# Layernorm, cumulative linear attention and gated feed-forward network with Hadamard-folded weights

A Trainium2 kernel in Tile, and a series of changes to it. Each change is traced through the code, then its result is given.

The kernel takes the sequences two at a time and applies layernorm, a linear attention whose key-value products are summed along the tokens, and a gated feed-forward network whose Hadamard transforms are folded into its weights. Large products are split into seven block products, P1 to P7, which TensorE accumulates in PSUM banks of the tags `px`, `py` and `pz` and which VectorE and ScalarE combine. Instructions are traced through `agenda`: `at` files a step at a place, and `advance` runs the steps of a span in order of place, so one weight's products interleave with the preparation of the next weights. In the first pass most weights are loaded into four `wpool` slots, folded or encoded, and stored in DRAM; later passes stream them back, with `get_w` keeping two weights ahead. Tile derives the semaphore waits between conflicting accesses from the order in which the accesses are traced.

## The inputs

The reference program's inputs, by name, type and shape:

~~~text
L0_attn_x: float32 [8, 512, 512]
L0_attn_Wq: float32 [512, 512]
L0_attn_bq: float32 [512]
L0_attn_Wk: float32 [512, 512]
L0_attn_bk: float32 [512]
L0_attn_Wv: float32 [512, 512]
L0_attn_bv: float32 [512]
L0_attn_Wo: float32 [512, 512]
L0_attn_bo: float32 [512]
L0_ffn_SU_ug: float32 [512]
L0_ffn_SU_dp: float32 [2048]
L0_ffn_Wscale_ug: float32 [4096]
L0_ffn_Wscale_dp: float32 [512]
L0_ffn_W_up: float32 [2048, 512]
L0_ffn_W_gate: float32 [2048, 512]
L0_ffn_W_down: float32 [512, 2048]
~~~

## The kernel

This version passes the check below.

~~~python
from contextlib import ExitStack, contextmanager
import concourse.bass as bass
import concourse.tile as tile
from concourse import mybir
from concourse.masks import make_identity
from concourse._compat import with_exitstack
F32 = mybir.dt.float32
AF = mybir.ActivationFunctionType
ALU = mybir.AluOpType
PSUM = bass.MemoryType.PSUM
DRAM = bass.MemoryType.DRAM
P1, P2, P7, P3, P4, P5, P6 = range(7)
@with_exitstack
def kernel_body(
    ctx: ExitStack,
    tc: tile.TileContext,
    x: bass.AP,
    wq_t: bass.AP,
    wk_t: bass.AP,
    wv_t: bass.AP,
    wo_t: bass.AP,
    wup_t: bass.AP,
    wgate_t: bass.AP,
    wdown_t: bass.AP,
    cols: bass.AP,
    bo: bass.AP,
    wscale_dp: bass.AP,
    out: bass.AP,
):
    nc = tc.nc
    P = 128
    B, L, D = x.shape
    FF = wup_t.shape[1]
    KD = D // P
    NT = L // P
    NF = FF // P
    NG = NF // 2
    NU = NG // 2
    H = L // 2
    EPS = 1e-5
    QSCALE = 32 ** -0.5
    const = ctx.enter_context(tc.tile_pool(name="const", bufs=1))
    xop = ctx.enter_context(tc.tile_pool(name="xop", bufs=1))
    hop = ctx.enter_context(tc.tile_pool(name="hop", bufs=2))
    wpool = ctx.enter_context(tc.tile_pool(name="wpool", bufs=4))
    xin = ctx.enter_context(tc.tile_pool(name="xin", bufs=1))
    t8 = ctx.enter_context(tc.tile_pool(name="t8", bufs=6))
    snap = ctx.enter_context(tc.tile_pool(name="snap", bufs=6))
    small = ctx.enter_context(tc.tile_pool(name="small", bufs=2))
    ps = ctx.enter_context(tc.tile_pool(name="ps", bufs=2, space=PSUM))
    dram = ctx.enter_context(tc.tile_pool(name="dram", bufs=1, space=DRAM))
    @contextmanager
    def background(behind=150):
        at = tc.cur_priority
        tc.cur_priority = at + behind
        yield
        tc.cur_priority = at
    cols_sb = const.tile([P, cols.shape[1]], F32, tag="cols", name="cols_sb")
    offs = {}
    at = 0
    for name, n in (
        ("bq", KD), ("bk", KD), ("bv", KD), ("su_ug", KD),
        ("su_dp", NF), ("w_up", NF), ("w_gate", NF),
    ):
        offs[name] = at
        at += n
    def col(name, i, n=1):
        return cols_sb[:, offs[name] + i : offs[name] + i + n]
    bo_r = const.tile([P, D], F32, tag="bo_r", name="bo_r")
    wsc_r = const.tile([P, P], F32, tag="wsc_r", name="wsc_r")
    ident = const.tile([P, P], F32, tag="ident", name="ident")
    had = const.tile([P, P], F32, tag="had", name="had")
    ones = const.tile([P, 1], F32, tag="ones", name="ones")
    su_ug = const.tile([P, KD], F32, tag="su_ug", name="su_ug")
    su_dp = const.tile([P, NF], F32, tag="su_dp", name="su_dp")
    def load_x(b, t=None, parts=1):
        if t is None:
            t = xin.tile([P, 3, 7, P], F32, tag="x", name=f"x_{b}")
            t = t.rearrange("p c s e -> p (c s e)")[:, : NT * D].rearrange("p (n d) -> p n d", n=NT)
        n = NT // parts
        for i in range(0, NT, n):
            nc.sync.dma_start(
                t[:, i : i + n], x[b, i * P : (i + n) * P, :].rearrange("(n p) d -> p n d", p=P)
            )
        return t
    def layernorm(b, xt, parts=1):
        n = NT // parts
        for i in range(0, NT, n):
            mv = small.tile([P, n, 2], F32, tag="mv", name=f"mv_{b}_{i}")
            for t in range(n):
                st = small.tile([P, 6], F32, tag="st", name=f"st_{b}_{i}_{t}")
                nc.vector.bn_stats(st, xt[:, i + t, :])
                nc.vector.bn_aggr(mv[:, t, :], st)
            rstd = small.tile([P, n], F32, tag="rstd", name=f"rstd_{b}_{i}")
            nc.vector.tensor_scalar(rstd, mv[:, :, 1], EPS, None, ALU.add)
            nc.scalar.activation(rstd, rstd, AF.Sqrt)
            nc.vector.reciprocal(rstd, rstd)
            for t in range(n):
                nc.vector.tensor_scalar(
                    xt[:, i + t, :], xt[:, i + t, :], mv[:, t, 0:1], rstd[:, t : t + 1],
                    ALU.subtract, ALU.mult,
                )
    def transposed(b, xt, xo):
        s = b % 2
        for t in range(NT):
            pt = ps.tile([P, KD, P], F32, tag="t", name=f"pt_{b}_{t}")
            for c in range(KD):
                nc.tensor.transpose(pt[:, c, :], xt[:, t, c * P : (c + 1) * P], ident)
            q = 2 * (t // 2)
            o = xo[:, :, q : q + 2, t % 2 * P : t % 2 * P + P]
            if s == 0:
                nc.scalar.copy(o[:, P1 : P2 + 1], pt.rearrange("p (h j) t -> p h j t", h=2))
            else:
                b12, b22 = pt[:, 0:2], pt[:, 2:4]
                nc.scalar.copy(o[:, P3], b22)
                nc.vector.tensor_tensor(o[:, P5], b12, o[:, P1], ALU.subtract)
                nc.vector.tensor_tensor(o[:, P6], b22, o[:, P5], ALU.subtract)
                nc.vector.tensor_tensor(o[:, P7], o[:, P3], b12, ALU.subtract)
        if s == 1:
            o = xo[:, :, 0:4]
            nc.vector.tensor_tensor(o[:, P4], o[:, P2], o[:, P6], ALU.subtract)
    def inner_tokens(xo):
        nc.vector.tensor_tensor(xo[:, :, P5], xo[:, :, P7], xo[:, :, P1], ALU.subtract)
        nc.vector.tensor_tensor(xo[:, :, P6], xo[:, :, P3], xo[:, :, P5], ALU.subtract)
        nc.vector.tensor_tensor(xo[:, :, P4], xo[:, :, P2], xo[:, :, P6], ALU.subtract)
    def inner_t3(xo, factors):
        for i in factors:
            nc.vector.tensor_tensor(xo[:, i, P7], xo[:, i, P3], xo[:, i, P7], ALU.subtract)
    def encode_tokens(eng, o):
        eng.tensor_tensor(o[..., P5, :], o[..., P7, :], o[..., P1, :], ALU.subtract)
        eng.tensor_tensor(o[..., P6, :], o[..., P3, :], o[..., P5, :], ALU.subtract)
        eng.tensor_tensor(o[..., P4, :], o[..., P2, :], o[..., P6, :], ALU.subtract)
        eng.tensor_tensor(o[..., P7, :], o[..., P3, :], o[..., P7, :], ALU.subtract)
    def encode_weights(eng, w):
        w = w.rearrange("p j s e -> p s j e") if len(w.shape) == 4 else w
        eng.tensor_tensor(w[:, P5], w[:, P7], w[:, P4], ALU.add)
        eng.tensor_tensor(w[:, P6], w[:, P5], w[:, P1], ALU.subtract)
        eng.tensor_tensor(w[:, P3], w[:, P2], w[:, P6], ALU.subtract)
        eng.tensor_tensor(w[:, P7], w[:, P1], w[:, P7], ALU.subtract)
    kept = {}
    inner = {}
    def new_w(name):
        return wpool.tile([P, 2, 7, P], F32, tag="w", name=f"w_{name}")
    def keep_w(name, w):
        d = dram.tile([P, 2 * 7 * P], F32, tag=f"d_{name}", name=f"d_{name}")
        nc.sync.dma_start(d, w.rearrange("p j s e -> p (j s e)"))
        kept[name] = d
        return w
    def stream_w(name):
        w = new_w("%s_%s" % (name[0], name[1] if type(name[1]) is int else "%d_%d" % name[1]))
        if name[0] == "gu":
            u, i = name[1]
            nc.sync.dma_start(w, inner[u][:, i])
        elif name[0] == "down":
            h, i = name[1]
            w = by_factor(w, 4)
            nc.sync.dma_start(w, wd[h][:, i])
        else:
            nc.sync.dma_start(flat(w), kept["%s_%d" % name])
            if name[0] == "o":
                w = by_factor(w)
        return w
    def raw_w(name, src, n0, dn, step, c0, dc):
        w = new_w(name)
        for a in range(2):
            tiles = src[:, c0 + a * dc : c0 + a * dc + P].rearrange("(n p) e -> p n e", p=P)
            for b in range(2):
                n = n0 + b * dn
                place = (P1, P2, P7, P4)[2 * a + b]
                nc.sync.dma_start(w[:, :, place, :], tiles[:, n : n + step + 1 : step])
        return w
    def flat(w):
        return w.rearrange("p j s e -> p (j s e)")
    def by_factor(w, n=1):
        w = flat(w) if len(w.shape) == 4 else w
        w = w[:, : 7 * n * 2 * P] if n == 1 else w[:, : n * 2 * P]
        return w.rearrange("p (s e) -> p s e", e=2 * P)
    def rows_w(w, src, n0, dn):
        for a in range(2):
            for b in range(2):
                n = n0 + b * dn
                nc.sync.dma_start(
                    w[:, (P1, P2, P7, P4)[2 * a + b]], src[n * P : (n + 1) * P, a * 2 * P : (a + 1) * 2 * P]
                )
    wd = [dram.tile([P, 7, 4, 2 * P], F32, tag=f"d_down_{h}", name=f"d_down_{h}") for h in range(2)]
    def down_w(u, j):
        t = t8.tile([P, 2, 7, P], F32, tag="t", name=f"wd_{u}_{j}")
        w = by_factor(t)
        rows_w(w, wd_f, u + NU * j, NG)
        def encode():
            encode_weights(nc.vector, w)
            nc.sync.dma_start(wd[u // 2][:, :, 2 * (u % 2) + j], w)
        at(8, encode)
    def inner_w(m, u, w0, w1):
        if u not in inner:
            inner[u] = dram.tile([P, 7, 2, 7, P], F32, tag=f"d_gu_{u}", name=f"d_gu_{u}")
        d = inner[u][:, :, ("gate", "up").index(m)]
        def store(c, t):
            nc.sync.dma_start(d[:, :, c, :], t)
        store(P1, w0[:, 0])
        store(P2, w0[:, 1])
        store(P4, w1[:, 1])
        t = xin.tile([P, 3, 7, P], F32, tag="x", name=f"s_{m}_{u}")
        nc.vector.tensor_tensor(t[:, 0], w1[:, 0], w1[:, 1], ALU.add)
        store(P5, t[:, 0])
        nc.vector.tensor_tensor(t[:, 1], t[:, 0], w0[:, 0], ALU.subtract)
        store(P6, t[:, 1])
        nc.vector.tensor_tensor(t[:, 2], w0[:, 1], t[:, 1], ALU.subtract)
        store(P3, t[:, 2])
        def s3():
            with background():
                nc.vector.tensor_tensor(t[:, 0], w0[:, 0], w1[:, 0], ALU.subtract)
                store(P7, t[:, 0])
        at(7, s3)
    agenda = []
    now = [0, 0]
    def at(place, fn):
        agenda.append((now[0] + place, now[1], fn))
        now[1] += 1
    def advance(n):
        end = now[0] + n
        while agenda and min(agenda)[0] < end:
            step = min(agenda, key=lambda e: e[:2])
            agenda.remove(step)
            now[0] = max(now[0], step[0])
            step[2]()
        now[0] = end
    def drain():
        advance(max([0] + [e[0] + 1 - now[0] for e in agenda]))
    def bank(tag, name, n):
        return ps.tile([P, n, L // n], F32, tag=tag, bufs={"px": 3, "py": 1, "pz": 2}[tag], name=f"{tag}_{name}")
    def group(name, ws, rhs, dst, then, bias=(None, None)):
        n = len(ws)
        u = n
        def product(p, i, first):
            for k in range(n):
                r = rhs(k, i)
                nc.tensor.matmul(
                    p.rearrange("p a t -> p (a t)") if len(r.shape) == 2 else p, ws[k][:, i, :], r,
                    start=(first and k == 0), stop=(k == n - 1), skip_group_check=True,
                )
        def snapshot(what, i):
            s = snap.tile([P, L], F32, tag="s", name=f"{what}_{name}")
            b = bias[min(i, 1)]
            p = px.rearrange("p a t -> p (a t)")
            if b is None:
                nc.scalar.copy(s, p)
            else:
                nc.scalar.activation(s, p, AF.Identity, bias=b)
            return s
        def output(i, s, p):
            nc.vector.tensor_tensor(dst[i], s, p.rearrange("p a t -> p (a t)"), ALU.add)
        px, py, pz = (bank(t, name, 2) for t in ("px", "py", "pz"))
        sums = {}
        def p1():
            product(px, P1, True)
            sums["a"] = snapshot("sa", 0)
        def p2():
            product(py, P2, True)
            output(0, sums["a"], py)
        def p6():
            product(px, P6, False)
            sums["b"] = snapshot("sb", 1)
        def p7():
            product(pz, P7, True)
        def p5():
            product(px, P5, False)
            sums["c"] = snapshot("sc", 2)
            output(2, sums["c"], pz)
        def p3():
            product(px, P3, False)
        def p4():
            product(pz, P4, False)
            output(1, sums["b"], pz)
            then(px.rearrange("p a t -> p (a t)"))
        at(0, p1)
        at(u, p2)
        at(3 * u, p6)
        at(5 * u, p7)
        at(6 * u, p5)
        at(9 * u, p3)
        at(11 * u, p4)
        advance(7 * u)
        between()
    def token_groups(name, n, tok, wts, dst, add=None, early=None, done=None):
        px, py, pz = {}, {}, {}
        sums, ws = {}, {}
        def product(p, i, g, first, ks=None):
            if i not in ws:
                ws[i] = wts(i)
            for k in ks or range(n):
                t = tok(k, i)
                for c in range(2):
                    nc.tensor.matmul(
                        p[:, c], t[:, (2 * g + c) * P : (2 * g + c + 1) * P], ws[i](k),
                        start=(first and k == 0 and c == 0), stop=(k == n - 1), skip_group_check=True,
                    )
        def read(what, o, a, s, g):
            if o is None:
                o = snap.tile([P, 2, 2 * P], F32, tag="s", name=f"{what}_{name}_{g}")
            if add is None:
                nc.scalar.copy(o, px[g])
            else:
                nc.vector.tensor_tensor(o, px[g], add(a, s, g), ALU.add)
            return o
        def output(o, p, a, s, g):
            nc.vector.tensor_tensor(dst(a, s, g), o, p, ALU.add)
            if done:
                done(a, s, g)
        def p1(g, ks=None):
            if g not in px:
                px[g] = bank("px", f"{name}_{g}", 2)
            product(px[g], P1, g, True, ks)
            if ks is None or n - 1 in ks:
                sums["a", g] = read("sa", None, 0, 0, g)
        def p7(g, ks=None):
            if g not in pz:
                pz[g] = bank("pz", f"{name}_{g}", 2)
            product(pz[g], P7, g, True, ks)
        def p2(g):
            py[g] = bank("py", f"{name}_{g}", 2)
            product(py[g], P2, g, True)
            output(sums["a", g], py[g], 0, 0, g)
        def p6(g):
            product(px[g], P6, g, False)
            sums["b", g] = read("sb", None, 1, 0, g)
        def p5(g):
            product(px[g], P5, g, False)
            s = read("sc", None, 1, 1, g)
            output(s, pz[g], 1, 1, g)
        def p3(g):
            product(px[g], P3, g, False)
            read("", dst(0, 1, g), 0, 1, g)
            if done:
                done(0, 1, g)
        def p4(g):
            product(pz[g], P4, g, False)
            output(sums["b", g], pz[g], 1, 0, g)
        steps = [(p, g) for p in (p1, p7) for g in range(2)]
        place = 0
        if early:
            a, b = range(early), range(early, n)
            for p, g in steps:
                at(place, lambda p=p, g=g: p(g, a))
                place += early
            place = max([place] + [e[0] - now[0] for e in agenda])
            for p, g in steps:
                at(place, lambda p=p, g=g: p(g, b))
                place += n - early
            steps = []
        steps += [(p2, 0), (p6, 0), (p2, 1), (p6, 1)]
        steps += [(p, g) for p in (p5, p3, p4) for g in range(2)]
        for p, g in steps:
            at(place, lambda p=p, g=g: p(g))
            place += n
        advance(place)
        between()
    def block_product(name, w, x, out, add, done):
        px, py, pz = (bank(t, name, 2) for t in ("px", "py", "pz"))
        sums = {}
        def product(p, i, first):
            for lane in range(2):
                nc.tensor.matmul(
                    p[:, lane], w[:, lane, i, :], x[:, i, :],
                    start=(first and lane == 0), stop=True, skip_group_check=True,
                )
        def read(what, m, q):
            s = snap.tile([P, 2, H], F32, tag="s", name=f"{what}_{name}")
            if add is None:
                nc.scalar.copy(s, px)
            else:
                nc.vector.tensor_tensor(s, px, add[:, m, :, q], ALU.add)
            return s
        def p1():
            product(px, P1, True)
            sums["a"] = read("sa", 0, 0)
        def p2():
            product(py, P2, True)
            nc.vector.tensor_tensor(out[:, 0, :, 0], sums["a"], py, ALU.add)
        def p7():
            product(pz, P7, True)
        def p6():
            product(px, P6, False)
            sums["b"] = read("sb", 1, 0)
        def p5():
            product(px, P5, False)
            sums["c"] = read("sc", 1, 1)
            nc.vector.tensor_tensor(out[:, 1, :, 1], sums["c"], pz, ALU.add)
        def p3():
            product(px, P3, False)
            if add is None:
                nc.scalar.copy(out[:, 0, :, 1], px)
            else:
                nc.vector.tensor_tensor(out[:, 0, :, 1], px, add[:, 0, :, 1], ALU.add)
        def p4():
            product(pz, P4, False)
            nc.vector.tensor_tensor(out[:, 1, :, 0], sums["b"], pz, ALU.add)
            if done:
                done()
        for place, fn in ((0, p1), (2, p2), (3, p7), (4, p6), (8, p5), (12, p3), (13, p4)):
            at(place, fn)
        advance(7)
    def x_rhs(xo):
        return lambda k, i: xo[:, i, k : k + 3 : 2, :]
    def attention(p, xo, get_w):
        co = hop.tile([P, 2, 7, L], F32, tag="h", name=f"co_{p}")
        def project(m, g, then):
            w = get_w(m, g)
            r = t8.tile([P, 2, 2, L], F32, tag="t", name=f"{m}_{p}_{g}")
            b = (col("b" + m, g), col("b" + m, g + 2))
            def whole(px):
                nc.scalar.activation(r[:, 0, 1], px, AF.Identity, bias=b[0])
                then(r)
            group(
                f"{m}_{p}_{g}", [w[:, 0], w[:, 1]], x_rhs(xo),
                (r[:, 0, 0], r[:, 1, 0], r[:, 1, 1]), whole, b,
            )
        def elu_plus_one(r, name):
            neg = t8.tile([P, 2, 2, L], F32, tag="t", name=f"neg_{name}")
            for h in range(2):
                nc.scalar.activation(neg[:, h], r[:, h], AF.Relu, scale=-1.0)
                nc.scalar.activation(neg[:, h], neg[:, h], AF.Exp, scale=-1.0)
                nc.vector.scalar_tensor_tensor(r[:, h], r[:, h], 1.0, neg[:, h], ALU.add, ALU.max)
        def heads(g):
            phi = {}
            def with_k(k):
                phi["k"] = k
                elu_plus_one(k, f"k_{p}_{g}")
            def with_v(v):
                k = phi["k"]
                for h in range(2):
                    nc.gpsimd.tensor_tensor(v[:, h], v[:, h], k[:, h], ALU.mult)
                    for s in range(2):
                        nc.vector.tensor_tensor_scan(
                            k[:, h, s], ones.to_broadcast([P, L]), v[:, h, s], 0.0, ALU.mult, ALU.add
                        )
            def with_q(q):
                k = phi["k"]
                elu_plus_one(q, f"q_{p}_{g}")
                for h in range(2):
                    nc.vector.scalar_tensor_tensor(
                        co[:, g, h : h + 3 : 2, :], k[:, h], QSCALE, q[:, h], ALU.mult, ALU.mult
                    )
                encode_tokens(nc.gpsimd, co[:, g])
            project("k", g, with_k)
            project("v", g, with_v)
            project("q", g, with_q)
        for g in range(2):
            heads(g)
        return co
    def put_by(name, t):
        d = dram.tile([P, NT * D], F32, tag=f"d_{name}", name=f"d_{name}")
        nc.sync.dma_start(d, t.rearrange("p n d -> p (n d)"))
        kept[name] = d
    def fetch(name):
        t = t8.tile([P, NT, D], F32, tag="t", name=name)
        nc.sync.dma_start(t.rearrange("p n d -> p (n d)"), kept[name])
        return t
    def block(t, a, g):
        return t[:, 2 * g : 2 * g + 2, a * 2 * P : (a + 1) * 2 * P]
    def project_out(p, co, get_w):
        ws = [get_w("o", k) for k in range(2)]
        r = [t8.tile([P, NT, D], F32, tag="t", name=f"o_{p}_{s}") for s in range(2)]
        def bias(a, s, g):
            return bo_r[:, a * 2 * P : (a + 1) * 2 * P].unsqueeze(1).to_broadcast([P, 2, 2 * P])
        token_groups(
            f"o_{p}", 2, lambda k, i: co[:, k, i, :], lambda i: lambda k: ws[k][:, i],
            lambda a, s, g: block(r[s], a, g), bias,
        )
        for s in range(2):
            put_by(f"s_{p}_{s}", r[s])
    def gate(p, f, xo, get_w):
        w = get_w("gate", f)
        g = t8.tile([P, 2, 2, L], F32, tag="t", name=f"g_{p}_{f}")
        def with_gate(px):
            nc.scalar.activation(g[:, 0, 0], g[:, 0, 0], AF.Silu, scale=col("w_gate", f))
            nc.scalar.activation(g[:, 0, 1], px, AF.Silu, scale=col("w_gate", f))
            nc.scalar.activation(g[:, 1], g[:, 1], AF.Silu, scale=col("w_gate", f + NG))
        group(
            f"gate_{p}_{f}", [w[:, 0], w[:, 1]], x_rhs(xo),
            (g[:, 0, 0], g[:, 1, 0], g[:, 1, 1]), with_gate,
        )
        return g
    def up(p, f, g, xo, ho, get_w):
        w = get_w("up", f)
        r = t8.tile([P, 2, 2, L], F32, tag="t", name=f"u_{p}_{f}")
        def with_up(px):
            nc.gpsimd.tensor_tensor(ho[:, P1], g[:, 0, 0], r[:, 0, 0], ALU.mult)
            nc.vector.tensor_tensor(ho[:, P7], g[:, 0, 1], px, ALU.mult)
            nc.gpsimd.tensor_tensor(ho[:, P2 : P3 + 1 : 2], g[:, 1], r[:, 1], ALU.mult)
            encode_tokens(nc.gpsimd, ho)
        group(
            f"up_{p}_{f}", [w[:, 0], w[:, 1]], x_rhs(xo),
            (r[:, 0, 0], r[:, 1, 0], r[:, 1, 1]), with_up,
        )
    def hidden_unit(p, u, xo, ho, get_w, last):
        def new(name):
            return t8.tile([P, 2, 2, 2, H], F32, tag="t", name=f"{name}_{p}_{u}")
        def outer(i, out, add=None, done=None):
            w = get_w("gu", (u, i))
            block_product(f"gu_{p}_{u}_{i}", w, xo[:, i], out, add, done)
        def whole(t, lane):
            return t[:, :, lane].rearrange("p m q t -> p m (q t)")
        def sub(eng, c, a, b):
            eng.tensor_tensor(ho[:, :, c], ho[:, :, a], ho[:, :, b], ALU.subtract)
        def gated(t, a, s, eng):
            g = whole(t, 0)
            for m in range(2):
                nc.scalar.activation(g[:, m], g[:, m], AF.Silu, scale=col("w_gate", u + m * NU + a * NG))
            eng.tensor_tensor(ho[:, :, (P1, P7, P2, P3)[2 * a + s]], g, whole(t, 1), ALU.mult)
        eng = nc.vector if last else nc.gpsimd
        ra, rv, ru1 = new("a"), new("v"), new("u1")
        rest = {}
        def with_u1():
            rest["u3"] = r = new("u3")
            for m in range(2):
                nc.gpsimd.tensor_tensor(r[:, m], ru1[:, m], rv[:, m], ALU.add)
        def with_r():
            for m in range(2):
                nc.gpsimd.tensor_tensor(rv[:, m], rv[:, m], rr[:, m], ALU.add)
            gated(rv, 1, 1, nc.gpsimd)
        def with_c12():
            gated(rest["u3"], 0, 1, eng)
            sub(eng, P5, P7, P1)
            sub(eng, P6, P3, P5)
            sub(eng, P7, P3, P7)
        def with_c21():
            gated(ru1, 1, 0, eng)
            sub(eng, P4, P2, P6)
        outer(P1, ra)
        outer(P5, rv)
        outer(P6, ru1, ra, with_u1)
        outer(P2, ra, ra, lambda: gated(ra, 0, 0, nc.gpsimd))
        rr = new("r")
        outer(P7, rr, ru1, with_r)
        while "u3" not in rest:
            advance(1)
        outer(P3, rest["u3"], rest["u3"], with_c12)
        outer(P4, ru1, rr, with_c21)
    def down(p, half, hos, get_w, ds=None, ss=None, ys=None):
        if half == 0:
            ds = [t8.tile([P, NT, D], F32, tag="t", name=f"dn_{p}_{s}") for s in range(2)]
        parts = {}
        def gated(a, s, g):
            d, r, y = (block(t[s], a, g) for t in (ds, ss, ys))
            nc.scalar.activation(d, d, AF.Silu)
            last = p == B // 2 - 1 and (a, s) == (1, 0)
            (nc.vector if last else nc.gpsimd).tensor_tensor(r, r, d, ALU.mult)
            nc.vector.tensor_tensor(y, y, r, ALU.add)
            parts[s, g] = parts.get((s, g), 0) + 1
            if parts[s, g] == 2:
                nc.sync.dma_start(
                    out[2 * p + s, 2 * g * P : (2 * g + 2) * P].rearrange("(n p) d -> p n d", p=P),
                    ys[s][:, 2 * g : 2 * g + 2],
                )
        def wts(i):
            w = get_w("down", (half, i))
            return lambda k: w[:, k]
        def at_ds(a, s, g):
            return block(ds[s], a, g)
        token_groups(
            f"dn_{p}_{half}", 4, lambda k, i: hos[k // 2][:, k % 2, i, :], wts, at_ds,
            at_ds if half else None, 3 if p == 0 else 2, gated if half else None,
        )
        if half == 0:
            for s in range(2):
                put_by(f"d_{p}_{s}", ds[s])
    def load_y(p, s):
        y = t8.tile([P, NT, D], F32, tag="t", name=f"y_{p}_{s}")
        nc.sync.dma_start(y, x[2 * p + s].rearrange("(n p) d -> p n d", p=P))
        return y
    def butterfly(eng, dst, src, h):
        s = src.rearrange("p (a t h) e -> p a t (h e)", t=2, h=h)
        d = dst.rearrange("p (a t h) e -> p a t (h e)", t=2, h=h)
        eng.tensor_tensor(d[:, :, 0], s[:, :, 0], s[:, :, 1], ALU.add)
        eng.tensor_tensor(d[:, :, 1], s[:, :, 0], s[:, :, 1], ALU.subtract)
    def folded_w(name, src, f):
        w = raw_w(f"{name}_{f}", src, 0, 2, 1, f * P, NG * P)
        places = (slice(P1, P7 + 1, 2), slice(P2, P4 + 1, 3))
        rs = []
        def butterflies():
            t = t8.tile([P, 2, 2, 2, 2, P], F32, tag="t", name=f"r_{name}_{f}")
            r2, r = t[:, 0], t[:, 1]
            rs.append(r)
            a, b = (w[:, :, place, :] for place in places)
            nc.vector.tensor_tensor(r2[:, 0], a, b, ALU.add)
            nc.vector.tensor_tensor(r2[:, 1], a, b, ALU.subtract)
            nc.vector.tensor_tensor(r[:, :, 0], r2[:, :, 0], r2[:, :, 1], ALU.add)
            nc.vector.tensor_tensor(r[:, :, 1], r2[:, :, 0], r2[:, :, 1], ALU.subtract)
        def fold():
            for b in range(2):
                p = ps.tile([P, 2, 2, P], F32, tag="t", name=f"pw_{name}_{f}_{b}")
                tc.keep_in_program_order(
                    nc.tensor.matmul(
                        p.rearrange("p j a e -> p (j a e)"), had,
                        rs[0][:, b].rearrange("p j a e -> p (j a e)"), start=True, stop=True,
                    )
                )
                for j in range(2):
                    nc.scalar.activation(
                        w[:, j, places[b], :], p[:, j], AF.Copy, scale=su_ug[:, 2 * b + j : 2 * b + j + 1]
                    )
            encode_weights(nc.vector, w)
            folded[name, f] = w
            if f >= NU:
                with background():
                    inner_w(name, f - NU, folded[name, f - NU], w)
        return w, [(10, butterflies), (5, fold)]
    folded = {}
    wd_f = dram.tile([FF, D], F32, tag="wd_f", name="wd_f")
    def butterflies_down(o, rs):
        r, r2 = rs[:, o % 2], rs[:, 2]
        nc.sync.dma_start(r, wdown_t[:, o * P : (o + 1) * P].rearrange("(c p) e -> p c e", p=P))
        nc.sync.dma_start(wsc_r, wscale_dp[o * P : (o + 1) * P].partition_broadcast(P))
        nc.vector.tensor_tensor(r, r, wsc_r.unsqueeze(1).to_broadcast([P, NF, P]), ALU.mult)
        butterfly(nc.vector, r2, r, 8)
        butterfly(nc.vector, r, r2, 4)
        butterfly(nc.vector, r2, r, 2)
        butterfly(nc.vector, r, r2, 1)
        return r
    def fold_down(o, r):
        for a in range(NF // 4):
            p = ps.tile([P, 4, P], F32, tag="t", name=f"pwd_{o}_{a}")
            tc.keep_in_program_order(
                nc.tensor.matmul(
                    p.rearrange("p c e -> p (c e)"), had,
                    r[:, 4 * a : 4 * a + 4].rearrange("p c e -> p (c e)"), start=True, stop=True,
                )
            )
            for c in range(4):
                nc.scalar.activation(
                    r[:, 4 * a + c], p[:, c], AF.Copy, scale=su_dp[:, 4 * a + c : 4 * a + c + 1]
                )
        nc.sync.dma_start(wd_f[:, o * P : (o + 1) * P].rearrange("(c p) e -> p c e", p=P), r)
    sources = {"q": wq_t, "k": wk_t, "v": wv_t}
    def first_w(m, g):
        if m == "gate":
            return folded_w(m, wgate_t, g)
        if m == "up":
            return folded_w(m, wup_t, g)
        name, eng = f"{m}_{g}", nc.gpsimd
        if m == "o":
            t = new_w(name)
            w = by_factor(t)
            rows_w(w, wo_t, g, 2)
        else:
            t = w = raw_w(name, sources[m], 0, 2, 1, g * P, 2 * P)
        def encode():
            encode_weights(eng, w)
            keep_w(name, t)
        return w, [(5, encode)]
    def later_w(m, g):
        return stream_w((m, g)), []
    queue = []
    for p in range(B // 2):
        queue += [(p, m, g) for g in range(2) for m in ("k", "v", "q")]
        for u in range(NU):
            if p == 0:
                queue += [(p, m, f) for m in ("gate", "up") for f in (u, u + NU)]
            else:
                queue += [(p, "gu", (u, i)) for i in (P1, P5, P6, P2, P7, P3, P4)]
            if u == 0:
                at_o = len(queue) - (2 if p == 0 else 0)
                queue[at_o:at_o] = [(p, "o", 0), (p, "o", 1)]
            if u % 2:
                queue += [(p, "down", (u // 2, i)) for i in (P1, P7, P2, P6, P5, P3, P4)]
    ahead = []
    def ask(n):
        while queue and len(ahead) < n:
            p, m, g = queue.pop(0)
            w, steps = (first_w if p == 0 and m != "down" else later_w)(m, g)
            ahead.append({"key": (m, g), "w": w, "steps": steps, "traced": 0, "asked": 0, "place": 0})
    def step_of(e):
        def step():
            if e["traced"] < len(e["steps"]):
                e["traced"] += 1
                e["steps"][e["traced"] - 1][1]()
        return step
    def get_w(m, g):
        ask(3)
        e = ahead.pop(0)
        w = e["w"]
        assert e["key"] == (m, g), (e["key"], m, g)
        for _ in e["steps"]:
            step_of(e)()
        for i, e in enumerate(ahead):
            left = i > 0 and e["key"][0] != "o"
            while e["asked"] < len(e["steps"]) - left:
                e["place"] = max(now[0] + e["steps"][e["asked"]][0], e["place"] + 4)
                at(e["place"] - now[0], step_of(e))
                e["asked"] += 1
        return w
    xs = [
        load_x(b, hop.tile([P, 2, 7, D], F32, tag="h", name=f"x_{b}")[:, 0, :NT], parts=2)
        for b in range(2)
    ]
    nc.scalar.dma_start(cols_sb, cols)
    nc.scalar.dma_start(bo_r, bo.partition_broadcast(P))
    make_identity(nc, ident)
    had2 = t8.tile([P, P], F32, tag="t", name="had2")
    src = ident
    for i in range(7):
        dst = had if i % 2 == 0 else had2
        s = src.rearrange("p (a t h) -> p a t h", t=2, h=1 << i)
        d = dst.rearrange("p (a t h) -> p a t h", t=2, h=1 << i)
        nc.gpsimd.tensor_tensor(d[:, :, 0, :], s[:, :, 0, :], s[:, :, 1, :], ALU.add)
        nc.gpsimd.tensor_tensor(d[:, :, 1, :], s[:, :, 0, :], s[:, :, 1, :], ALU.subtract)
        src = dst
    xo = xop.tile([P, 7, 7, H], F32, tag="xo", name="xo_0")
    for b in range(2):
        layernorm(b, xs[b], parts=2)
        transposed(b, xs[b], xo)
    nc.vector.memset(ones, 1.0)
    nc.vector.tensor_scalar(su_ug, col("su_ug", 0, KD), D ** -0.5, None, ALU.mult)
    nc.vector.scalar_tensor_tensor(
        su_dp, col("su_dp", 0, NF), FF ** -0.5, col("w_up", 0, NF), ALU.mult, ALU.mult
    )
    rs = hop.tile([P, 3, NF, P], F32, tag="h", name="rd")
    rd = {}
    groups = [0]
    plan = {}
    for o, (a, b) in enumerate(((0, 2), (4, 6), (6, 8), (8, 10))):
        plan.setdefault(a, []).append(lambda o=o: rd.update({o: butterflies_down(o, rs)}))
        plan.setdefault(b, []).insert(0, lambda o=o: fold_down(o, rd[o]))
    for n, u, j in ((10, 0, 0), (10, 0, 1), (11, 1, 0), (11, 1, 1), (16, 2, 0), (17, 2, 1), (18, 3, 0), (19, 3, 1)):
        plan.setdefault(n, []).append(lambda u=u, j=j: down_w(u, j))
    def between():
        for step in plan.pop(groups[0], []):
            with background():
                step()
        groups[0] += 1
    for p in range(B // 2):
        if p:
            with background():
                inner_tokens(xo)
        co = attention(p, xo, get_w)
        if p:
            inner_t3(xo, (P1, P5, P6, P2, P7))
            at(9, lambda: inner_t3(xo, (P3, P4)))
        more = p + 1 < B // 2
        hos = []
        def next_x():
            xs = [load_x(2 * p + 2), load_x(2 * p + 3)]
            for s in range(2):
                layernorm(2 * p + 2 + s, xs[s])
            return xs
        for u in range(NU):
            if p == 0:
                gs = [gate(p, u, xo, get_w)]
                gs.append(gate(p, u + NU, xo, get_w))
                if u == 0:
                    project_out(p, co, get_w)
                ho = hop.tile([P, 2, 7, L], F32, tag="h", name=f"ho_{p}_{u}")
                for m in range(2):
                    up(p, u + m * NU, gs[m], xo, ho[:, m], get_w)
            else:
                ho = hop.tile([P, 2, 7, L], F32, tag="h", name=f"ho_{p}_{u}")
                hidden_unit(p, u, xo, ho, get_w, u % 2 == 1)
                if u == 0:
                    project_out(p, co, get_w)
            hos.append(ho)
            if more and u == (2 if p else 3):
                xs = next_x()
            if u == 1:
                down(p, 0, hos, get_w)
                hos = []
        if more:
            xo = xop.tile([P, 7, 7, H], F32, tag="xo", name=f"xo_{p + 1}")
            for s in range(2):
                transposed(2 * p + 2 + s, xs[s], xo)
        ds, ss = [], []
        for s in range(2):
            ds.append(fetch(f"d_{p}_{s}"))
            ss.append(fetch(f"s_{p}_{s}"))
        ys = [load_y(p, s) for s in range(2)]
        down(p, 1, hos, get_w, ds, ss, ys)
        drain()
_OUT = (8, 512, 512)
def kernel(**inputs):
    import numpy as np
    import concourse.bacc as bacc
    from concourse.bass_utils import run_bass_kernel_spmd
    a = {k[3:]: np.asarray(v) for k, v in inputs.items()}
    def columns(v):
        return v.reshape(-1, 128).T
    laid = {
        "x": a["attn_x"],
        "wq_t": a["attn_Wq"].T,
        "wk_t": a["attn_Wk"].T,
        "wv_t": a["attn_Wv"].T,
        "wo_t": a["attn_Wo"].T,
        "wup_t": a["ffn_W_up"].T,
        "wgate_t": a["ffn_W_gate"].T,
        "wdown_t": a["ffn_W_down"].T,
        "cols": np.concatenate(
            [
                columns(a[n])
                for n in (
                    "attn_bq", "attn_bk", "attn_bv", "ffn_SU_ug", "ffn_SU_dp", "ffn_Wscale_ug",
                )
            ],
            axis=1,
        ),
        "bo": a["attn_bo"],
        "wscale_dp": a["ffn_Wscale_dp"],
    }
    nc = bacc.Bacc("TRN2", target_bir_lowering=False, num_devices=1)
    arrays, args = {}, []
    for name, v in laid.items():
        v = np.ascontiguousarray(v)
        arrays[f"in_{name}_dram"] = v
        args.append(
            nc.dram_tensor(f"in_{name}_dram", v.shape, mybir.dt.from_np(v.dtype), kind="ExternalInput").ap()
        )
    args.append(nc.dram_tensor("out_0_dram", _OUT, F32, kind="ExternalOutput").ap())
    with tile.TileContext(nc) as tc:
        kernel_body(tc, *args)
    r = run_bass_kernel_spmd(nc, [arrays], core_ids=[0])
    return r.results[0]["out_0_dram"]
~~~

## The check

Each version is built for the chip and then run in the instruction-level simulator with its race detector on. The run must end, and the outputs must be finite and agree with the reference within bounds. A version can fail by a data race (a PSUM bank conflict among them), a semaphore race, a deadlock, NaN or inf, wrong values, a read of memory that it has not written, or a refusal by the build. The simulator fills memory that was never written with NaN and refuses most reads of bytes that still belong to an earlier tile. Tile gives a tile its slot at its first write; tiles of one tag take their slots in the order in which the code first writes them, while other ready work may be reordered; a deadlock over slots is found when the kernel is built.

## Change 1, to the kernel above

~~~diff
--- before.py
+++ after.py
@@ -218,13 +218,11 @@
         agenda.append((now[0] + place, now[1], fn))
         now[1] += 1
     def advance(n):
-        end = now[0] + n
-        while agenda and min(agenda)[0] < end:
+        now[0] += n
+        while agenda and min(agenda)[0] < now[0]:
             step = min(agenda, key=lambda e: e[:2])
             agenda.remove(step)
-            now[0] = max(now[0], step[0])
             step[2]()
-        now[0] = end
     def drain():
         advance(max([0] + [e[0] + 1 - now[0] for e in agenda]))
     def bank(tag, name, n):
~~~

The change makes `advance` move `now[0]` to the end of its span before running any agenda step, so `at` calls made inside a step count from that end. Two things are to be checked: whether `s3` still comes before any later write that needs its `xin` or `wpool` slots, and whether weights requested inside `down` steps are folded and encoded before `group` reads them.

`fold` of weight `f + NU` runs in the 14-unit group of weight `f`, or right after it for gate 6, and `at(7, s3)` now counts from that group's end, so `s3` falls 21 units after its start. The `wpool` slot of `w0` passes to the fourth tile after it, first written by the `ask(3)` 28 units after that start; `w1`'s passes no earlier. `xin` has one slot: `inner_w` is called at 89, 145, 173, 201, 294, 313, 341 and 369, each `s3` follows 16 units later (7 for the call at 294), and `next_x` loads at 392. Each `s3` precedes the next write of its slots.

The first `down` covers 224 to 280, so a `get_w` in its steps sees 280 and files gate 2's `butterflies` at 290 and `fold` at 294. Gate 2's group starts at 280, but its `get_w` first calls `step_of(e)()` per step; `traced` is 0, so both run before `group` files a product. Gate 6 has `butterflies` at 290 and `fold` in its own `get_w` at 294.

Verdict: it passes the check.

Result: the version passed the check.

## Change 2, to the kernel above

~~~diff
--- before.py
+++ after.py
@@ -608,10 +608,12 @@
         return w, [(10, butterflies), (5, fold)]
     folded = {}
     wd_f = dram.tile([FF, D], F32, tag="wd_f", name="wd_f")
+    def load_down(o, rs):
+        r = rs[:, o % 2]
+        nc.sync.dma_start(r, wdown_t[:, o * P : (o + 1) * P].rearrange("(c p) e -> p c e", p=P))
+        nc.sync.dma_start(wsc_r, wscale_dp[o * P : (o + 1) * P].partition_broadcast(P))
     def butterflies_down(o, rs):
         r, r2 = rs[:, o % 2], rs[:, 2]
-        nc.sync.dma_start(r, wdown_t[:, o * P : (o + 1) * P].rearrange("(c p) e -> p c e", p=P))
-        nc.sync.dma_start(wsc_r, wscale_dp[o * P : (o + 1) * P].partition_broadcast(P))
         nc.vector.tensor_tensor(r, r, wsc_r.unsqueeze(1).to_broadcast([P, NF, P]), ALU.mult)
         butterfly(nc.vector, r2, r, 8)
         butterfly(nc.vector, r, r2, 4)
@@ -719,7 +721,8 @@
     rd = {}
     groups = [0]
     plan = {}
-    for o, (a, b) in enumerate(((0, 2), (4, 6), (6, 8), (8, 10))):
+    for o, (n, a, b) in enumerate(((0, 0, 2), (2, 4, 6), (4, 6, 8), (6, 8, 10))):
+        plan.setdefault(n, []).append(lambda o=o: load_down(o, rs))
         plan.setdefault(a, []).append(lambda o=o: rd.update({o: butterflies_down(o, rs)}))
         plan.setdefault(b, []).insert(0, lambda o=o: fold_down(o, rd[o]))
     for n, u, j in ((10, 0, 0), (10, 0, 1), (11, 1, 0), (11, 1, 1), (16, 2, 0), (17, 2, 1), (18, 3, 0), (19, 3, 1)):
~~~

The change moves the two loads of `butterflies_down` into `load_down`, which the plan runs up to two groups before the butterflies. Two things are to be checked: whether each load of `wsc_r` is issued after the previous `butterflies_down` has read it, and whether `rs[:, o % 2]` is reloaded only after the `fold_down` that last used that half has stored it.

The plan now reads, in order: group 0 `load_down(0)`, `butterflies_down(0)`; group 2 `fold_down(0)`, `load_down(1)`; group 4 `butterflies_down(1)`, `load_down(2)`; group 6 `fold_down(1)`, `butterflies_down(2)`, `load_down(3)`; group 8 `fold_down(2)`, `butterflies_down(3)`; group 10 `fold_down(3)`. `wsc_r` is one tile, read only by the first multiply of `butterflies_down`. Each later load of it is traced after the previous multiply and before its own, so the tracked accesses make the DMA wait for the one and hold back the other.

Half 0 of `rs` serves `o` 0 and 2, half 1 serves 1 and 3. The store to `wd_f` that ends `fold_down(0)` is in group 2, and half 0 is reloaded in group 4. `fold_down(1)` heads group 6 and `load_down(3)` ends it. The Trainium skill's page "DMA: Bandwidth & Descriptors" says a shared queue does not order two DMAs; the tracked write-after-read supplies the semaphore wait. The scratch `rs[:, 2]` is never loaded.

Verdict: it passes the check.

Result: the version passed the check.

## Change 3, to the kernel above

~~~diff
--- before.py
+++ after.py
@@ -665,30 +665,24 @@
             if u % 2:
                 queue += [(p, "down", (u // 2, i)) for i in (P1, P7, P2, P6, P5, P3, P4)]
     ahead = []
+    last = {}
     def ask(n):
         while queue and len(ahead) < n:
             p, m, g = queue.pop(0)
             w, steps = (first_w if p == 0 and m != "down" else later_w)(m, g)
-            ahead.append({"key": (m, g), "w": w, "steps": steps, "traced": 0, "asked": 0, "place": 0})
-    def step_of(e):
-        def step():
-            if e["traced"] < len(e["steps"]):
-                e["traced"] += 1
-                e["steps"][e["traced"] - 1][1]()
-        return step
+            ahead.append(((m, g), w, steps))
     def get_w(m, g):
         ask(3)
-        e = ahead.pop(0)
-        w = e["w"]
-        assert e["key"] == (m, g), (e["key"], m, g)
-        for _ in e["steps"]:
-            step_of(e)()
-        for i, e in enumerate(ahead):
-            left = i > 0 and e["key"][0] != "o"
-            while e["asked"] < len(e["steps"]) - left:
-                e["place"] = max(now[0] + e["steps"][e["asked"]][0], e["place"] + 4)
-                at(e["place"] - now[0], step_of(e))
-                e["asked"] += 1
+        key, w, steps = ahead.pop(0)
+        assert key == (m, g), (key, m, g)
+        while steps:
+            steps.pop(0)[1]()
+        for i, (key, _, steps) in enumerate(ahead):
+            left = 1 + (i > 0 and key[0] != "o")
+            while steps and len(steps) >= left:
+                place, step = steps.pop(0)
+                last[key] = max(now[0] + place, last.get(key, 0) + 4)
+                at(last[key] - now[0], step)
         return w
     xs = [
         load_x(b, hop.tile([P, 2, 7, D], F32, tag="h", name=f"x_{b}")[:, 0, :NT], parts=2)
@@ -719,10 +713,10 @@
     rd = {}
     groups = [0]
     plan = {}
-    for o, (a, b) in enumerate(((0, 2), (4, 6), (6, 8), (8, 10))):
+    for o, (a, b) in enumerate(((0, 2), (5, 7), (7, 9), (9, 11))):
         plan.setdefault(a, []).append(lambda o=o: rd.update({o: butterflies_down(o, rs)}))
         plan.setdefault(b, []).insert(0, lambda o=o: fold_down(o, rd[o]))
-    for n, u, j in ((10, 0, 0), (10, 0, 1), (11, 1, 0), (11, 1, 1), (16, 2, 0), (17, 2, 1), (18, 3, 0), (19, 3, 1)):
+    for n, u, j in ((11, 0, 0), (11, 0, 1), (12, 1, 0), (12, 1, 1), (16, 2, 0), (17, 2, 1), (18, 3, 0), (19, 3, 1)):
         plan.setdefault(n, []).append(lambda u=u, j=j: down_w(u, j))
     def between():
         for step in plan.pop(groups[0], []):
~~~

The change hands each weight step to the agenda once, so `get_w` runs only steps not yet handed over, and shifts several `plan` entries one group later. Two things are to be checked: whether every step on the agenda runs before `group` reads its weight, and whether `down_w` stores all of `wd[0]` before `stream_w` issues a read of it.

`get_w` pops one entry, leaves two, and hands the nearer one's remaining steps to the agenda, so only the very first `k` weight runs a step inside `get_w`. In a group starting at T the next weight's last step is filed by T + 6, and its products begin at T + 14. The `o` weights encode at 89 and 103, before `project_out` at 112. Gate 2, asked for inside `down`, has `butterflies` at 274 and `fold` at 278, before its group at 280. Every step runs in time.

`down_w(1, 0)` and `down_w(1, 1)` stand at plan entry 12, which `between` runs at unit 196. They load rows only; `at(8, encode)` files the stores into blocks 2 and 3 of `wd[0]` at 204. Blocks 0 and 1 are stored at 190.

`up(1)` follows at 196. Its `ask(3)` reaches down factor P1, and `nc.sync.dma_start(w, wd[h][:, i])` reads all four blocks. Traced ahead of the stores at 204, this read waits for neither of them, so two of its four blocks are never-written DRAM, which the simulator fills with NaN.

Verdict: it produces NaN or inf.

Result: the version produced NaN or inf.

~~~text
NonfiniteError: d_down_0_92 has 65536 nan elements, 50%
~~~

## Change 4, to the kernel above

~~~diff
--- before.py
+++ after.py
@@ -665,30 +665,24 @@
             if u % 2:
                 queue += [(p, "down", (u // 2, i)) for i in (P1, P7, P2, P6, P5, P3, P4)]
     ahead = []
+    last = {}
     def ask(n):
         while queue and len(ahead) < n:
             p, m, g = queue.pop(0)
             w, steps = (first_w if p == 0 and m != "down" else later_w)(m, g)
-            ahead.append({"key": (m, g), "w": w, "steps": steps, "traced": 0, "asked": 0, "place": 0})
-    def step_of(e):
-        def step():
-            if e["traced"] < len(e["steps"]):
-                e["traced"] += 1
-                e["steps"][e["traced"] - 1][1]()
-        return step
+            ahead.append(((m, g), w, steps))
     def get_w(m, g):
         ask(3)
-        e = ahead.pop(0)
-        w = e["w"]
-        assert e["key"] == (m, g), (e["key"], m, g)
-        for _ in e["steps"]:
-            step_of(e)()
-        for i, e in enumerate(ahead):
-            left = i > 0 and e["key"][0] != "o"
-            while e["asked"] < len(e["steps"]) - left:
-                e["place"] = max(now[0] + e["steps"][e["asked"]][0], e["place"] + 4)
-                at(e["place"] - now[0], step_of(e))
-                e["asked"] += 1
+        key, w, steps = ahead.pop(0)
+        assert key == (m, g), (key, m, g)
+        while steps:
+            steps.pop(0)[1]()
+        for i, (key, _, steps) in enumerate(ahead):
+            left = 1 + (i > 0 and key[0] != "o")
+            while steps and len(steps) >= left:
+                place, step = steps.pop(0)
+                last[key] = max(now[0] + place, last.get(key, 0) + 4)
+                at(last[key] - now[0], step)
         return w
     xs = [
         load_x(b, hop.tile([P, 2, 7, D], F32, tag="h", name=f"x_{b}")[:, 0, :NT], parts=2)
~~~

The change replaces the counted steps in `ahead` with lists popped as steps go to the agenda, so `get_w` runs only steps still in the list. Two things are to be checked: whether each agenda step runs before the first product that reads its weight, and whether `butterflies` always runs before the `fold` that reads `rs[0]`.

`ask(3)` fills `ahead` to three and `get_w` pops one; for the nearer of the two left, `left` is 1, so all its steps are handed over. Every entry but the first `k` is thus popped with an empty list. In a group starting at T the last step is filed by T + 6, and the next products begin at T + 14. The `o` weights encode at 89 and 103, before 112; up 0 has 122 and 126, before 140. Inside the first `down`, `now[0] = max(now[0], step[0])` gives each step its own place: P3 at 264 files gate 2's `butterflies` at 274, P4 at 272 files its `fold` at 278, and its group starts at 280. Gate 6 has 282 and 286, before 294.

`folded_w` lists `butterflies` first and `steps.pop(0)` keeps that order. `last.get(key, 0) + 4` places `fold` at least 4 units behind, and `advance` runs the smallest place first. Keys with steps occur once, in the first pass, so `last` holds no stale place, and no `fold` is left for the direct loop.

Verdict: it passes the check.

Result: the version passed the check.

## Change 5, on top of change 4

~~~diff
--- before.py
+++ after.py
@@ -218,13 +218,11 @@
         agenda.append((now[0] + place, now[1], fn))
         now[1] += 1
     def advance(n):
-        end = now[0] + n
-        while agenda and min(agenda)[0] < end:
+        now[0] += n
+        while agenda and min(agenda)[0] < now[0]:
             step = min(agenda, key=lambda e: e[:2])
             agenda.remove(step)
-            now[0] = max(now[0], step[0])
             step[2]()
-        now[0] = end
     def drain():
         advance(max([0] + [e[0] + 1 - now[0] for e in agenda]))
     def bank(tag, name, n):
~~~

The change makes `advance` set `now[0]` to the end of its span before running steps, so places asked for inside a step count from that end. Two things are to be checked: whether `s3` reads `w0` and `w1` while they hold their `wpool` slots, and whether steps that `get_w` schedules from inside `down` run before `gate` products read those weights.

Gate 4's `fold` runs at 89 in a span that ends at 98, so `s3` falls at 105, and `w0`'s slot is first rewritten at 112. The pairs up to `down` keep that margin of 7. For gates 2 and 6 `s3` falls at 315, behind gate 3's first write at 308; but a tile's release depends on all its accessors and `s3` needs nothing of gate 3, so both weights keep their slots until read.

The first `down` covers 224 to 280, and its steps see `now[0]` at 280. P3's `get_w` pops gate 2's `butterflies` to 290; P4's pops its `fold` to max(285, 294) = 294. At 280 gate 2's `get_w` finds an empty list and runs nothing.

Products P1 and P2, at 280 and 282, read loaded but unfolded weights: wrong, yet written. P6 at 286 reads elements 768 to 895, which only `encode_weights` in that `fold` writes. Four tiles earlier the slot held down factor P6, whose 1024 elements cover them, so the matmul reads bytes still belonging to that tile.

Verdict: it reads memory that it has not written, or goes out of bounds.

Result: the version read memory that it had not written, or went out of bounds.

~~~text
RuntimeError: Attempt to read data for sbuf tensor w_gate_2_1423 (id: 153) accessed memory that's potentially conflicting with
  - w_down_0_6_1318 (line 143, id: 143)
~~~
